# A change to a kernel

A Trainium2 kernel in Tile. Each change is traced through the code before it is run; then its result is given, and at the end why.

## The kernel

This version passes the check below.

~~~python
from contextlib import ExitStack
import concourse.bass as bass
import concourse.tile as tile
from concourse import mybir
from concourse._compat import with_exitstack
from concourse.masks import make_identity
F32 = mybir.dt.float32
F32R = mybir.dt.float32r
I32 = mybir.dt.int32
AF = mybir.ActivationFunctionType
ALU = mybir.AluOpType
AX = mybir.AxisListType
P = 128
EPS = 1e-5
@with_exitstack
def kernel_body(
    ctx: ExitStack,
    tc: tile.TileContext,
    x: bass.AP,
    Wq: bass.AP,
    Wk: bass.AP,
    Wv: bass.AP,
    Wg: bass.AP,
    Ws: bass.AP,
    Wo: bass.AP,
    g_norm: bass.AP,
    gate_w: bass.AP,
    up_w: bass.AP,
    down_w: bass.AP,
    gate_scale: bass.AP,
    up_scale: bass.AP,
    down_scale: bass.AP,
    out: bass.AP,
):
    nc = tc.nc
    B, T, D = x.shape
    DK = M = 64
    DV = 128
    H = Wq.shape[1] // DK
    FF = gate_w.shape[1]
    NT = T // P
    KC = D // P
    HG = 2
    NG = H // HG
    HM = HG * M
    HV = HG * DV
    TH = T // 2
    NH = NT * HG
    NFC = FF // P
    QSCALE = DK ** -0.5
    const = ctx.enter_context(tc.tile_pool(name="const", bufs=1))
    xpool = ctx.enter_context(tc.tile_pool(name="xpool", bufs=2))
    one = ctx.enter_context(tc.tile_pool(name="one", bufs=1))
    two = ctx.enter_context(tc.tile_pool(name="two", bufs=2))
    dram = ctx.enter_context(tc.tile_pool(name="dram", bufs=1, space=bass.MemoryType.DRAM))
    ps1 = ctx.enter_context(tc.tile_pool(name="ps1", bufs=1, space=bass.MemoryType.PSUM))
    ps2 = ctx.enter_context(tc.tile_pool(name="ps2", bufs=2, space=bass.MemoryType.PSUM))
    ps3 = ctx.enter_context(tc.tile_pool(name="ps3", bufs=3, space=bass.MemoryType.PSUM))
    turn = [0]
    held = {}
    def once(step):
        left = [step]
        def run():
            if left:
                left.pop()()
        return run
    def bank(name, n=None):
        if n is None:
            n = turn[0]
            turn[0] = (n + 1) % 3
        if n in held:
            held.pop(n)()
        return ps1.tile([P, 512], F32, tag=f"bank{n}", name=name)
    ident = const.tile([P, P], F32, tag="ident", name="ident")
    make_identity(nc, ident)
    tri = const.tile([P, P], F32, tag="tri", name="tri")
    nc.gpsimd.memset(tri, 1.0)
    nc.gpsimd.affine_select(
        out=tri,
        in_=tri,
        compare_op=ALU.is_ge,
        fill=0.0,
        base=0,
        pattern=[[1, P]],
        channel_multiplier=-1,
    )
    mhalf = const.tile([P, NH], F32, tag="mhalf", name="mhalf")
    nc.gpsimd.memset(mhalf, -0.5)
    QMAX = 464.0
    NS = 2 * NFC + 1
    srow = const.tile([NS, P], F32, tag="srow", name="srow")
    scol = const.tile([P, NS], F32, tag="scol", name="scol")
    gw = scol[:, 2 * NFC : NS]
    def load_scales():
        nc.gpsimd.dma_start(srow[0:NFC, :], gate_scale.rearrange("(c p) -> c p", p=P))
        nc.gpsimd.dma_start(srow[NFC : 2 * NFC, :], up_scale.rearrange("(c p) -> c p", p=P))
        nc.gpsimd.dma_start(srow[2 * NFC : NS, :], g_norm.rearrange("(c p) -> c p", p=P))
    def scale_columns():
        pt = bank("ps_scol")
        nc.tensor.transpose(pt[:, :NS], srow, ident[:NS, :NS])
        nc.vector.tensor_copy(scol, pt[:, :NS])
    DELTA = 2.0 ** -12
    UNDER = 1.0 - 2.0 ** -13
    MATRICES = {"s": (Ws, HM), "k": (Wk, HM), "q": (Wq, HM), "g": (Wg, HV), "v": (Wv, 2 * HV), "o": (Wo, D)}
    CHUNKS = {nm: HG if nm == "o" else KC for nm in MATRICES}
    wt = {}
    split = {}
    work = []
    pace = [1]
    def other(count=None):
        for _ in range(count or pace[0]):
            if work:
                work.pop(0)[1]()
    def piece():
        while work:
            name, run = work.pop(0)
            run()
            if not name.endswith("_"):
                break
    def need(key):
        while any(name == key for name, _ in work):
            other(1)
    RAW = 1024
    raw = {}
    to_fetch = []
    for g in range(NG):
        names = [nm for nm in MATRICES if nm != "v" or g % 2 == 1]
        if g == 0:
            names = "vo"
        for nm in names:
            n = g if nm != "v" else 0 if g == 0 else (g + 1) // 2
            if nm != "v" or n < NG // 2:
                parts = max(1, CHUNKS[nm] * MATRICES[nm][1] // RAW)
                to_fetch += [(nm, n, part, CHUNKS[nm] // parts) for part in range(parts)]
    fetched = [0]
    def fetch():
        if to_fetch:
            nm, g, part, chunks = to_fetch.pop(0)
            src, width = MATRICES[nm]
            tag = f"raw{fetched[0] % 2}"
            fetched[0] += 1
            w = one.tile([P, RAW], F32, tag=tag, name=f"raw_{nm}_{g}_{part}")[:, : chunks * width]
            if nm == "o":
                rows = src[g * HV : (g + 1) * HV, :]
            else:
                rows = src[part * chunks * P : (part + 1) * chunks * P, g * width : (g + 1) * width]
            nc.sync.dma_start(
                w.rearrange("p (c n) -> p c n", c=chunks), rows.rearrange("(c p) n -> p c n", p=P)
            )
            raw.setdefault((nm, g), []).append(w)
    def fetch_first():
        fetch()
        fetch()
        for tag, names in (("og", "sk"), ("oT", "q"), ("w_o", "g")):
            if names == "g":
                load_tokens(1, x)
            w = one.tile([P, 2, RAW // 2], F32, tag=tag, name=f"raw_{names}")
            for i, nm in enumerate(names):
                src, width = MATRICES[nm]
                to = w[:, i, :] if nm != "g" else w.rearrange("p i n -> p (i n)")
                nc.sync.dma_start(
                    to.rearrange("p (c n) -> p c n", c=KC),
                    src[:, :width].rearrange("(c p) n -> p c n", p=P),
                )
                raw[nm, 0] = [to]
    def load_matrix(nm, g, first):
        words = CHUNKS[nm] * MATRICES[nm][1]
        def begin():
            wt[nm] = one.tile([P, 3, words], F32R, tag=f"w_{nm}", name=f"w_{nm}_{g}")
        if not first:
            begin()
            nc.sync.dma_start(wt[nm].bitcast(F32), split[nm, g])
            return
        scale = QSCALE if nm == "q" else 1.0
        pieces = words // 512
        def source(n):
            per = min(pieces, RAW // 512)
            return raw[nm, g][n // per][:, n % per * 512 : (n % per + 1) * 512]
        def high(n):
            if n == 0:
                begin()
            w = wt[nm]
            nc.scalar.mul(w[:, 0, n * 512 : (n + 1) * 512], source(n), UNDER * scale)
        def rest(n):
            w = wt[nm]
            cols = slice(n * 512, (n + 1) * 512)
            hi, lo = w[:, 0, cols].bitcast(F32), w[:, 1, cols].bitcast(F32)
            if scale == 1.0:
                nc.vector.tensor_tensor(w[:, 1, cols], source(n), hi, ALU.subtract)
            else:
                nc.vector.scalar_tensor_tensor(
                    w[:, 1, cols], source(n), scale, hi, ALU.mult, ALU.subtract
                )
            nc.vector.scalar_tensor_tensor(w[:, 2, cols], hi, DELTA, lo, ALU.mult, ALU.subtract)
            if (n + 1) * 512 % RAW == 0 or n + 1 == pieces:
                if g > 0 or nm == "o":
                    fetch()
            if n + 1 == pieces:
                split[nm, g] = dram.tile(
                    [P, 3, words], F32, tag=f"split_{nm}_{g}", name=f"split_{nm}_{g}"
                )
                nc.sync.dma_start(split[nm, g], w.bitcast(F32))
        def step(n):
            if n + 1 < pieces:
                high(n + 1)
            rest(n)
        work.append((nm + "_", lambda: high(0)))
        work.extend((nm, lambda n=n: step(n)) for n in range(pieces))
    steps = []
    def turned():
        return bool(work) and work[0][0][:3] == "xs_"
    def next_step():
        if steps:
            steps.pop(0)()
    stream = [dram.tile([T, D], F32, tag=f"stream_{b}", name=f"stream_{b}") for b in range(B)]
    x1 = {}
    def load_tokens(b, source, pool=one, tag="tokens"):
        x1[b] = pool.tile([P, NT, D], F32, tag=tag, name=f"x1_{b}")
        nc.sync.dma_start(x1[b], source[b].rearrange("(n p) d -> p n d", p=P))
    unscaled = []
    def scale_low():
        while unscaled:
            lo = unscaled.pop(0)
            nc.scalar.mul(lo, lo.bitcast(F32), 1.0 / DELTA)
    xs = {}
    whole = []
    def layernorm(b, which, n_bank=None, between=None):
        src = x1[b]
        dst = []
        def begin():
            dst.extend(
                xpool.tile([P, KC, T], F32R, tag=f"xs{i}", name=f"xs{which}_{b}_{i}")
                for i in range(4 - which)
            )
            xs[b] = dst
        start = (b, which) == (0, 1)
        if start:
            begin()
            whole.append(one.tile([P, KC, T], F32, tag="y", name="xn_whole"))
        stats = two.tile([P, NT, 6], F32, tag="stats", name=f"stats{which}_{b}")
        mv = two.tile([P, NT, 2], F32, tag="mv", name=f"mv{which}_{b}")
        rstd = two.tile([P, NT], F32, tag="rstd", name=f"rstd{which}_{b}")
        xn, pts = {}, {}
        def measure(n):
            nc.vector.bn_stats(stats[:, n, :], src[:, n, :])
            nc.vector.bn_aggr(mv[:, n, :], stats[:, n, :])
            nc.vector.tensor_scalar_add(rstd[:, n : n + 1], mv[:, n, 1:2], EPS)
            nc.gpsimd.tensor_tensor(rstd[:, n : n + 1], rstd[:, n : n + 1], mhalf[:, n : n + 1], ALU.pow)
        def normalise(n):
            xn[n] = two.tile([P, D], F32, tag="xn", name=f"xn{which}_{b}_{n}")
            nc.vector.tensor_scalar(
                xn[n], src[:, n, :], mv[:, n, 0:1], rstd[:, n : n + 1], ALU.subtract, ALU.mult
            )
        def transposes(n):
            pt = bank(f"ps_xn{which}_{b}_{n}", n_bank).rearrange("p (c t) -> p c t", c=KC)
            for c in range(KC):
                nc.tensor.transpose(pt[:, c, :], xn[n][:, c * P : (c + 1) * P], ident)
            hi = dst[0][:, :, n * P : (n + 1) * P]
            if start:
                nc.scalar.copy(whole[0][:, :, n * P : (n + 1) * P], pt)
            elif which == 1:
                nc.scalar.mul(hi, pt, UNDER)
            else:
                nc.scalar.copy(hi, pt)
            pts[n] = pt
        def parts(n):
            cols = slice(n * P, (n + 1) * P)
            hi, lo = dst[0][:, :, cols].bitcast(F32), dst[1][:, :, cols]
            src = whole[0][:, :, cols] if start else pts[n]
            scale_low()
            nc.vector.tensor_tensor(lo, src, hi, ALU.subtract)
            if which == 1:
                nc.vector.scalar_tensor_tensor(
                    dst[2][:, :, cols], lo.bitcast(F32), -1.0 / DELTA, hi, ALU.mult, ALU.add
                )
                unscaled.append(lo)
                if n + 1 == NT:
                    work.insert(0, (f"xs_{b}", scale_low))
        def first_parts():
            for n in range(NT):
                cols = slice(n * P, (n + 1) * P)
                nc.scalar.mul(dst[0][:, :, cols], whole[0][:, :, cols], UNDER)
            return [(f"xs_{b}", lambda n=n: parts(n)) for n in range(NT)]
        if start:
            for n in range(NT):
                measure(n)
                if n > 0:
                    normalise(n - 1)
                    transposes(n - 1)
                if n == 2:
                    between()
            normalise(NT - 1)
            transposes(NT - 1)
            return first_parts
        key = f"xn{which}_{b}_"
        todo = [(key + "m", lambda n=n: measure(n)) for n in range(NT)]
        todo.insert(2, (key + "0", lambda: normalise(0)))
        todo.insert(4, (key + "1", lambda: normalise(1)))
        at = min([i for i, (name, _) in enumerate(work) if name == "round"], default=len(work))
        work[at:at] = todo
        def step(n):
            need(key + "m")
            need(key + str(n))
            transposes(n)
            run = once(lambda: parts(n))
            held[(turn[0] - 1) % 3 if n_bank is None else n_bank] = run
            at = 0
            while at < len(work) and work[at][0] == f"xs_{b}":
                at += 1
            work.insert(at, (f"xs_{b}", run))
            if n + 2 < NT:
                work.insert(at + 1, (key + str(n + 2), lambda: normalise(n + 2)))
        def transposing():
            begin()
            steps.extend(lambda n=n: step(n) for n in range(NT))
        return transposing
    BIG = 3.0e38
    rounded = [
        dram.tile([P, 3, D], F32, tag=f"rounded_{c}", name=f"rounded_{c}") for c in range(NFC)
    ]
    to_round = [(c, m) for c in range(NFC) for m in range(3)]
    staged = []
    pieces_in = []
    def stage():
        if to_round:
            c, m = to_round.pop(0)
            cols = slice(c * P, (c + 1) * P)
            if not pieces_in:
                pieces_in.extend(one.tile([P, 2, D], F32, tag=tag, name="qw") for tag in ("raw0", "qw"))
            at = (3 * c + m) % 4
            w = pieces_in[at // 2][:, at % 2, :]
            if m < 2:
                src = (gate_w, up_w)[m][:, cols].rearrange("(c p) n -> p c n", p=P)
                nc.sync.dma_start(w.rearrange("p (c n) -> p c n", n=P), src)
            else:
                nc.sync.dma_start(w, down_w[cols, :])
            staged.append((c, m, w))
    def quantize():
        got = {}
        def first():
            c, m, w = got["w"] = staged.pop(0)
            at = one.tile([P, 2, D], F32, tag="raw1", name=f"q_{c}_{m}")
            a, t = got["a"], got["t"] = at[:, 0, :], at[:, 1, :]
            nc.vector.tensor_scalar(t.bitcast(I32), w.bitcast(I32), 0x7FFFFFFF, None, ALU.bitwise_and)
            nc.vector.tensor_scalar(a.bitcast(I32), w.bitcast(I32), 0x7F800000, None, ALU.bitwise_and)
        def second():
            a, t = got["a"], got["t"]
            stage()
            nc.vector.tensor_scalar(t, t, QMAX, BIG, ALU.is_gt, ALU.mult)
            nc.vector.scalar_tensor_tensor(a, a, 2.0 ** -6, t, ALU.max, ALU.max)
        def third():
            (c, m, w), a, t = got["w"], got["a"], got["t"]
            nc.vector.scalar_tensor_tensor(t, a, 1.5 * 2.0 ** 20, w, ALU.mult, ALU.add)
            nc.vector.scalar_tensor_tensor(w, a, -1.5 * 2.0 ** 20, t, ALU.mult, ALU.add)
            nc.sync.dma_start(rounded[c][:, m, :], w)
        return [first, second, third]
    PLACES = (
        ["w_s", "w_k", "w_q", "w_v", "w_v", "w_v", "w_v", "w_g", "w_g", "xs2", "v", "xs2"]
    )
    SHARED = {"w_v": 4, "w_g": 2}
    fw = {}
    shared = {}
    def load_ffn(c):
        tag = PLACES[c]
        if tag in SHARED:
            if tag not in shared:
                w = one.tile([P, SHARED[tag], 3, D], F32R, tag=tag, name=f"wf_{c}")
                shared[tag] = [w[:, i] for i in range(SHARED[tag])]
            w = shared[tag].pop(0)
        else:
            pool = {"xs2": xpool, "v": two}.get(tag, one)
            w = pool.tile([P, 3, D], F32R, tag=tag, name=f"wf_{c}")
        nc.sync.dma_start(w.bitcast(F32), rounded[c])
        fw[c] = [w[:, i, :] for i in range(3)]
    def products(nm, c, col0, low):
        width = MATRICES[nm][1]
        return wt[nm][:, low, c * width + col0 : c * width + col0 + P]
    class Projection:
        def __init__(self, nm, b, col0, name):
            self.nm, self.b, self.col0, self.name = nm, b, col0, name
        def main(self, to):
            self.p = ps3.tile([P, T], F32, tag="proj", name=f"ps_{self.name}")
            for i in range(2):
                for c in range(KC):
                    nc.tensor.matmul(
                        self.p, products(self.nm, c, self.col0, i), xs[self.b][i][:, c, :],
                        start=(i == 0 and c == 0), stop=(i == 1 and c == KC - 1),
                    )
            self.to = to
            nc.scalar.mul(to, self.p, 1.0 + DELTA)
        def whole(self):
            p = ps3.tile([P, T], F32, tag="proj", name=f"ps_{self.name}")
            width = MATRICES[self.nm][1]
            for c in range(KC):
                at = c * width + self.col0
                nc.tensor.matmul(
                    p, raw[self.nm, 0][0][:, at : at + P], whole[0][:, c, :],
                    start=(c == 0), stop=(c == KC - 1),
                )
            return p
        def mixed(self):
            self.m = ps3.tile([P, T], F32, tag="proj", name=f"ps_{self.name}_m")
            for c in range(KC):
                nc.tensor.matmul(
                    self.m, products(self.nm, c, self.col0, 2), xs[self.b][2][:, c, :],
                    start=(c == 0), stop=(c == KC - 1),
                )
            nc.vector.tensor_tensor(self.to, self.to, self.m, ALU.subtract)
    def project(nm, b, name, to, between=None):
        if name == f"{nm}_0_0":
            p = Projection(nm, b, 0, name).whole()
            nc.scalar.mul(to, p, QSCALE if nm == "q" else 1.0)
            if between:
                between()
            return
        p = Projection(nm, b, 0, name)
        p.main(to)
        if between:
            between()
        p.mixed()
    def project_v(b, n, name, to):
        if name == f"v_0_0_{n}":
            p = ps3.tile([P, 2 * HV], F32, tag="proj", name=f"ps_{name}")
            for c in range(KC):
                w = raw["v", 0][c // 2].rearrange("p (c n) -> p c n", c=2)
                nc.tensor.matmul(
                    p, whole[0][:, c, n * P : (n + 1) * P], w[:, c % 2, :],
                    start=(c == 0), stop=(c == KC - 1),
                )
            nc.scalar.copy(to, p)
            return
        p = ps3.tile([P, 2 * HV], F32, tag="proj", name=f"ps_{name}")
        m = ps3.tile([P, 2 * HV], F32, tag="proj", name=f"ps_{name}_m")
        for dst, which in ((p, (0, 1)), (m, (2,))):
            for i in which:
                for c in range(KC):
                    nc.tensor.matmul(
                        dst,
                        xs[b][i][:, c, n * P : (n + 1) * P],
                        wt["v"][:, i, c * 2 * HV : (c + 1) * 2 * HV],
                        start=(i == which[0] and c == 0),
                        stop=(i == which[-1] and c == KC - 1),
                    )
            if dst is p:
                nc.scalar.mul(to, p, 1.0 + DELTA)
        nc.vector.tensor_tensor(to, to, m, ALU.subtract)
    def transpose_4(src, name, n_bank=None):
        pt = bank(name, n_bank).rearrange("p (n t) -> p n t", n=NT)
        for n in range(NT):
            s = src[:, n, :] if len(src.shape) == 3 else src[:, n * P : (n + 1) * P]
            nc.tensor.transpose(pt[:, n, :], s, ident)
        return pt
    def diagonal_blocks(lT, rT, name):
        if name[0] == "a":
            pa = [ps2.tile([P, T], F32, tag="acc", name=f"ps_{name}_{h}") for h in range(HG)]
        else:
            pa = [bank(f"ps_{name}_{h}") for h in range(HG)]
        pa = [p.rearrange("p (n t) -> p n t", n=NT) for p in pa]
        for n in range(NT):
            cols = slice(n * P, (n + 1) * P)
            for h in range(HG):
                rows = slice(h * M, (h + 1) * M)
                nc.tensor.matmul(pa[h][:, n, :], lT[rows, cols], rT[rows, cols], start=True, stop=True)
        blocks = []
        for h in range(HG):
            a = one.tile([P, NT, P], F32, tag=f"a{h}", name=f"{name}_{h}")
            nc.vector.tensor_tensor(a, pa[h], tri.unsqueeze(1).to_broadcast([P, NT, P]), ALU.mult)
            blocks.append(a)
        return blocks
    def states(left, right, right0, width, name):
        pt = bank(name)[:, : (NT - 1) * width].rearrange("p (n w) -> p n w", w=width)
        for n in range(NT - 1):
            for h in range(HG):
                nc.tensor.matmul(
                    pt[h * M : (h + 1) * M, n, :],
                    left[:, n, h * M : (h + 1) * M],
                    right[:, n, right0 + h * width : right0 + (h + 1) * width],
                    start=True,
                    stop=True,
                )
        return pt
    def add_up(state, pt):
        nc.vector.tensor_copy(state[:, 0, :], pt[:, 0, :])
        for n in range(1, NT - 1):
            nc.vector.tensor_tensor(state[:, n, :], pt[:, n, :], state[:, n - 1, :], ALU.add)
    both_v = {}
    class Heads:
        def __init__(self, g, b):
            self.u, self.g, self.b = f"{g}_{b}", g, b
            self.v0 = g % 2 * HV
            self.sg = []
            self.y = {}
        def slots(self):
            self.eT = one.tile([P, T], F32, tag="eT", name=f"eT_{self.u}")
            project("s", self.b, f"s_{self.u}", self.eT)
            nc.vector.tensor_scalar(self.eT, self.eT, 32.0, -32.0, ALU.min, ALU.max)
            nc.scalar.activation(self.eT, self.eT, AF.Exp)
            self.rzT = one.tile([P, T], F32, tag="rzT", name=f"rzT_{self.u}")
        def keys(self, between):
            self.kT = one.tile([P, T], F32, tag="kT", name=f"kT_{self.u}")
            project("k", self.b, f"k_{self.u}", self.kT, between)
        def queries(self, between):
            self.qT = one.tile([P, T], F32, tag="qT", name=f"qT_{self.u}")
            project("q", self.b, f"q_{self.u}", self.qT, between)
        def values(self, n):
            if n == 0:
                both_v[self.b] = two.tile([P, NT, 2 * HV], F32, tag="v", name=f"v_{self.u}")
            project_v(self.b, n, f"v_{self.u}_{n}", both_v[self.b][:, n, :])
        def running_sum(self):
            self.z = one.tile([P, T], F32, tag="th", name=f"z_{self.u}")
            nc.vector.tensor_tensor_scan(self.z, self.eT, self.eT, 0.0, ALU.add, ALU.max)
            nc.scalar.activation(self.rzT, self.z, AF.Ln)
            nc.scalar.activation(self.rzT, self.rzT, AF.Exp, scale=-1.0)
        def inverse(self):
            nc.vector.scalar_tensor_tensor(self.z, self.z, -1.0, self.rzT, ALU.mult, ALU.mult)
            nc.vector.scalar_tensor_tensor(self.rzT, self.z, 2.0, self.rzT, ALU.add, ALU.mult)
        def turn_e(self):
            pt = transpose_4(self.eT, f"ps_e_{self.u}")
            self.e = one.tile([P, NT, HM], F32, tag="e", name=f"e_{self.u}")
            nc.scalar.copy(self.e, pt)
        def turn_k(self):
            pt = transpose_4(self.kT, f"ps_kn_{self.u}")
            self.kn = one.tile([P, NT, HM], F32, tag="kn", name=f"kn_{self.u}")
            nc.scalar.copy(self.kn, pt)
        def key_states(self):
            pt = states(self.kn, self.e, 0, M, f"ps_sk_{self.u}")
            self.sk = one.tile([P, NT - 1, M], F32, tag="sk", name=f"sk_{self.u}")
            add_up(self.sk, pt)
        def query_key(self):
            self.a = diagonal_blocks(self.kT, self.qT, f"a_{self.u}")
        def slot_scores(self):
            pok = ps2.tile([P, T], F32, tag="acc", name=f"ps_ok_{self.u}")
            for n in range(1, NT):
                cols = slice(n * P, (n + 1) * P)
                for h in range(HG):
                    rows = slice(h * M, (h + 1) * M)
                    nc.tensor.matmul(
                        pok[rows, cols], self.sk[rows, n - 1, :], self.qT[rows, cols],
                        start=(n == 1), stop=False,
                    )
            for n in range(NT):
                for h in range(HG):
                    rows = slice(h * M, (h + 1) * M)
                    nc.tensor.matmul(
                        pok[rows, n * P : (n + 1) * P],
                        self.e[:, n, rows],
                        self.a[h][:, n, :],
                        start=False,
                        stop=(n == NT - 1),
                    )
            self.okT = one.tile([P, T], F32, tag="kn", name=f"okT_{self.u}")
            nc.vector.tensor_tensor(self.okT, pok, self.rzT, ALU.mult)
        def softmax(self):
            pt = transpose_4(self.okT, f"ps_okn_{self.u}")
            pt = pt.rearrange("p n (h m) -> p (n h) m", m=M)
            mx = two.tile([P, NH], F32, tag="mx", name=f"mx_{self.u}")
            nc.vector.tensor_reduce(mx, pt, AX.X, ALU.max)
            self.ok = one.tile([P, NH, M], F32, tag="ok", name=f"ok_{self.u}")
            nc.vector.tensor_tensor(
                self.ok, pt, mx.unsqueeze(2).to_broadcast([P, NH, M]), ALU.subtract
            )
        def softmax_exp(self):
            nc.scalar.activation(self.ok, self.ok, AF.Exp)
            self.sm = two.tile([P, NH], F32, tag="sm", name=f"sm_{self.u}")
        def softmax_sum(self):
            nc.vector.tensor_reduce(self.sm, self.ok, AX.X, ALU.add)
            nc.vector.scalar_tensor_tensor(self.sm, self.sm, EPS, self.sm, ALU.mult, ALU.mult)
        def value_states(self):
            pt = states(self.e, both_v[self.b], self.v0, DV, f"ps_sv_{self.u}")
            self.sv = one.tile([P, NT - 1, DV], F32, tag="sv", name=f"sv_{self.u}")
            add_up(self.sv, pt)
        def slot_weights(self):
            ok = self.ok.rearrange("p (n h) m -> p n (h m)", h=HG)
            pt = transpose_4(ok, f"ps_w_{self.u}")
            self.wT = one.tile([P, T], F32, tag="kn", name=f"wT_{self.u}")
            nc.vector.tensor_tensor(self.wT, pt.rearrange("p n t -> p (n t)"), self.rzT, ALU.mult)
        def weight_slot(self):
            self.bb = diagonal_blocks(self.eT, self.wT, f"b_{self.u}")
        def read_out(self):
            po = [
                ps2.tile([P, NT, DV], F32, tag="acc", name=f"ps_ov_{self.u}_{h}") for h in range(HG)
            ]
            for n in range(1, NT):
                for h in range(HG):
                    rows = slice(h * M, (h + 1) * M)
                    nc.tensor.matmul(
                        po[h][:, n, :],
                        self.wT[rows, n * P : (n + 1) * P],
                        self.sv[rows, n - 1, :],
                        start=(n == 1),
                        stop=False,
                    )
            for h in range(HG):
                for n in range(NT):
                    nc.tensor.matmul(
                        po[h][:, n, :],
                        self.bb[h][:, n, :],
                        both_v[self.b][:, n, self.v0 + h * DV : self.v0 + (h + 1) * DV],
                        start=False,
                        stop=(n == NT - 1),
                    )
            self.og = one.tile([P, HG, NT, DV], F32, tag="og", name=f"og_{self.u}")
            rs = two.tile([P, HG, NT], F32, tag="rs", name=f"rs_{self.u}")
            for h in range(HG):
                nc.scalar.activation(self.og[:, h], po[h], AF.Square)
                nc.vector.tensor_reduce(rs[:, h, :], self.og[:, h], AX.X, ALU.add)
            nc.vector.scalar_tensor_tensor(
                rs, rs, 1.0 / DV, self.sm.rearrange("p (n h) -> p h n", h=HG), ALU.mult, ALU.add
            )
            nc.gpsimd.tensor_tensor(rs, rs, mhalf.rearrange("p (h n) -> p h n", h=HG), ALU.pow)
            self.po, self.rs = po, rs
        def scale_output(self):
            nc.vector.tensor_tensor(
                self.og[:, 0], self.po[0], self.rs[:, 0].unsqueeze(2).to_broadcast([P, NT, DV]), ALU.mult
            )
        def scale_other(self):
            for n in range(NT):
                nc.scalar.activation(
                    self.og[:, 1, n, :], self.po[1][:, n, :], AF.Copy, scale=self.rs[:, 1, n : n + 1]
                )
        def gate_main(self, h):
            self.sg.append(one.tile([P, T], F32, tag=f"sg{h}", name=f"sg_{self.u}_{h}"))
            self.pg = Projection("g", self.b, h * DV, f"g_{self.u}_{h}")
            if self.u == "0_0":
                nc.scalar.copy(self.sg[h], self.pg.whole())
            else:
                self.pg.main(self.sg[h])
        def gate_mixed(self, h):
            self.pg.mixed()
        def gate_silu(self, h):
            nc.scalar.activation(self.sg[h], self.sg[h], AF.Silu)
        def turn_output(self, h, n_bank=None):
            if h == 0:
                self.oT = one.tile([P, 3, HG, T], F32R, tag="oT", name=f"oT_{self.u}")
            pt = transpose_4(self.og[:, h], f"ps_oT_{self.u}_{h}", n_bank)
            nc.vector.scalar_tensor_tensor(
                self.sg[h], pt.rearrange("p n t -> p (n t)"), gw, self.sg[h],
                ALU.mult, ALU.mult,
            )
        def high_output(self, h):
            nc.scalar.mul(self.oT[:, 0, h, :], self.sg[h], UNDER)
        def split_output(self, h):
            hi, lo, less = (self.oT[:, i, h, :] for i in range(3))
            nc.vector.tensor_tensor(lo, self.sg[h], hi.bitcast(F32), ALU.subtract)
            nc.vector.scalar_tensor_tensor(
                less, lo.bitcast(F32), -1.0 / DELTA, hi.bitcast(F32), ALU.mult, ALU.add
            )
        def low_output(self, h):
            lo = self.oT[:, 1, h, :]
            nc.scalar.mul(lo, lo.bitcast(F32), 1.0 / DELTA)
        def project_output(self, n):
            name = f"ps_o_{self.u}_{n}"
            p = ps3.tile([P, D], F32, tag="proj", name=name)
            m = ps3.tile([P, D], F32, tag="proj", name=name + "_m")
            for dst, which in ((p, (0, 1)), (m, (2,))):
                for i in which:
                    for h in range(HG):
                        nc.tensor.matmul(
                            dst,
                            self.oT[:, i, h, n * P : (n + 1) * P],
                            wt["o"][:, i, h * D : (h + 1) * D],
                            start=(i == which[0] and h == 0),
                            stop=(i == which[-1] and h == HG - 1),
                        )
            if n == 0:
                self.y_all = one.tile([P, NT, D], F32, tag="y", name=f"y_{self.u}")
            y = self.y_all[:, n, :]
            nc.scalar.mul(y, p, 1.0 + DELTA)
            self.y[n] = y, m
        def add_output(self, n):
            y, m = self.y.pop(n)
            nc.vector.tensor_tensor(y, y, m, ALU.subtract)
            nc.gpsimd.dma_start(stream[self.b][n * P : (n + 1) * P, :], y, accum_op=ALU.add)
    def exp_and_log():
        nc.scalar.preload_act_table_set("natural_log_exp_and_others")
    def first_unit():
        X = Heads(0, 0)
        def between():
            for nm in "skqv":
                load_matrix(nm, 0, True)
            for item in [item for item in work if item[0] in ("s_", "k_", "q_")]:
                work.remove(item)
                item[1]()
            X.values(0)
        parts = layernorm(0, 1, between=between)
        for _ in range(7):
            piece()
        transposing = layernorm(1, 1)
        X.values(1)
        work.extend(parts())
        load_matrix("g", 0, True)
        other(3)
        X.slots()
        other(1)
        X.keys(X.running_sum)
        other(2)
        X.queries(None)
        X.turn_e()
        X.turn_k()
        other(2)
        X.values(2)
        other(1)
        X.key_states()
        X.inverse()
        X.values(3)
        fetch()
        fetch()
        load_matrix("o", 0, True)
        other(1)
        transposing()
        next_step()
        other(2)
        X.query_key()
        next_step()
        other(3)
        X.gate_main(0)
        piece()
        X.slot_scores()
        X.value_states()
        next_step()
        next_step()
        X.softmax()
        X.softmax_exp()
        other(2)
        X.gate_main(1)
        X.slot_weights()
        X.gate_silu(0)
        X.gate_silu(1)
        exp_and_log()
        X.weight_slot()
        X.softmax_sum()
        need("xs_0")
        piece()
        X.read_out()
        return X
    def attention(g, b, before, load, gated):
        X = Heads(g, b)
        even = g % 2 == 0
        small = other if even or b > 1 or pace[0] > 1 else piece
        def output(n):
            before.project_output(n)
            before.add_output(n)
        def early_step():
            if not any(name.endswith("_m") for name, _ in work):
                next_step()
        need(f"xs_{b}")
        need("s")
        X.slots()
        load("s")
        if not even:
            early_step()
        before.scale_output()
        need("k")
        def running_sum():
            before.scale_other()
            X.running_sum()
            small()
        X.keys(running_sum)
        load("k")
        if not even:
            early_step()
        need("q")
        X.queries(other if even or turned() else None)
        load("q")
        X.turn_e()
        if even:
            X.turn_k()
            next_step()
            if turned():
                other(1)
            need("v")
            X.values(0)
            X.values(1)
            before.turn_output(0)
            before.high_output(0)
            before.turn_output(1)
            before.high_output(1)
            X.key_states()
            X.inverse()
            X.query_key()
            other()
            X.values(2)
            before.split_output(0)
            before.low_output(0)
            other()
            next_step()
            X.values(3)
            before.split_output(1)
            before.low_output(1)
            other()
            next_step()
        else:
            before.turn_output(0)
            X.turn_k()
            before.turn_output(1)
            before.high_output(0)
            before.high_output(1)
            X.query_key()
            X.key_states()
            before.split_output(0)
            before.split_output(1)
            X.inverse()
            if work and work[0][0] == "o":
                other()
        need("g")
        X.gate_main(0)
        if not even:
            before.low_output(0)
            before.low_output(1)
        X.gate_mixed(0)
        if even:
            other()
            next_step()
        elif work and work[0][0] == "o":
            other()
        X.gate_main(1)
        X.gate_mixed(1)
        load("g")
        if even:
            load("v")
        gated()
        X.gate_silu(0)
        X.gate_silu(1)
        exp_and_log()
        X.slot_scores()
        X.value_states()
        X.softmax()
        if not turned():
            small()
        need("o")
        before.project_output(0)
        X.softmax_exp()
        before.add_output(0)
        before.project_output(1)
        X.slot_weights()
        before.add_output(1)
        X.softmax_sum()
        next_step()
        output(2)
        output(3)
        load("o")
        X.weight_slot()
        small()
        if even or b > 1 or steps:
            other()
        next_step()
        X.read_out()
        return X
    def project_split(w, b, name):
        pp = ps3.tile([P, T], F32, tag="proj", name=name)
        for c in range(KC):
            for k in range(2):
                nc.tensor.matmul(
                    pp,
                    w[:, c * P : (c + 1) * P],
                    xs[b][k][:, c, :],
                    start=(c == 0 and k == 0),
                    stop=(c == KC - 1 and k == 1),
                )
        return pp
    KEPT = 3
    def ffn_hidden(b, c):
        u = f"{b}_{c}"
        gs = scol[:, c : c + 1]
        us = scol[:, NFC + c : NFC + c + 1]
        pg = project_split(fw[c][0], b, f"ps_fg_{u}")
        act = one.tile([P, T], F32, tag=("th", "kn")[c % 2], name=f"act_{u}")
        nc.scalar.activation(act, pg, AF.Silu, scale=gs)
        pu = project_split(fw[c][1], b, f"ps_fu_{u}")
        h = one.tile([P, T], F32, tag=("a0", "a1")[c % 2], name=f"h_{u}")
        nc.vector.scalar_tensor_tensor(h, pu, us, act, ALU.mult, ALU.mult)
        at = c - NFC + KEPT if b == B - 1 else -1
        tag = ("w_o", "og", "oT")[at] if at >= 0 else ("raw0", "raw1")[c % 2]
        both = one.tile([P, 2, T], F32R, tag=tag, name=f"both_{u}")
        hi, lo = both[:, 0, :], both[:, 1, :]
        nc.scalar.copy(hi, h)
        nc.vector.tensor_tensor(lo, h, hi.bitcast(F32), ALU.subtract)
        return hi, lo
    def ffn_down(b, chunks, sums, dsc):
        def end(n):
            y = two.tile([P, D], F32, tag="xn", name=f"y_{b}_{n}")
            nc.vector.tensor_tensor(y, sums[n], dsc, ALU.mult)
            nc.vector.tensor_tensor(x1[b][:, n, :], x1[b][:, n, :], y, ALU.add)
            nc.sync.dma_start(out[b, n * P : (n + 1) * P, :], x1[b][:, n, :])
        def product(n, chunk):
            c, parts = chunk
            for k in range(2):
                nc.tensor.matmul(
                    sums[n],
                    parts[k][:, n * P : (n + 1) * P],
                    fw[c][2],
                    start=(c == 0 and k == 0),
                    stop=(c == NFC - 1 and k == 1),
                )
        for ns in ((2, 3), (0,), (1,)):
            for n in ns:
                for chunk in chunks[:-1]:
                    product(n, chunk)
            for n in ns:
                product(n, chunks[-1])
                if chunks[-1][0] == NFC - 1:
                    end(n)
    EVERY = {
        mybir.EngineType.PE,
        mybir.EngineType.DVE,
        mybir.EngineType.Activation,
        mybir.EngineType.Pool,
        mybir.EngineType.SP,
    }
    with tc.manual_schedule(engines=EVERY):
        blocks = x[0].rearrange("(n p) d -> p n d", p=P)
        x1[0] = two.tile([P, NT, D], F32, tag="v", name="x1_0")
        for n in range(NT):
            nc.sync.dma_start(x1[0][:, n, :], blocks[:, n, :])
        exp_and_log()
        fetch_first()
        for b in range(2):
            nc.sync.dma_start(stream[b], x[b])
        load_scales()
        units = [(g, b) for b0 in range(0, B, 2) for g in range(NG) for b in (b0, b0 + 1)]
        before = first_unit()
        scale_columns()
        to_come = [3 * NFC]
        transposing = []
        for i, (g, b) in enumerate(units[1:], 1):
            def load(nm):
                after = (i + 1 + 2 * (nm == "v")) // 2 * 2
                if b == B - 1 and after == len(units):
                    for c, tag in enumerate(PLACES):
                        if tag == f"w_{nm}":
                            load_ffn(c)
                elif nm == "o":
                    if b % 2 == 0:
                        load_matrix("o", g, i < len(units) // 2)
                elif b % 2 == 1 and after < len(units):
                    n = units[after][0]
                    load_matrix(nm, n // 2 if nm == "v" else n, after < len(units) // 2)
            def gated():
                pace[0] = 1 + (pace[0] > 1 and i > 1)
                if g == NG - 2 and b % 2 == 1:
                    transposing[:] = [layernorm(*((2, 1) if b == 1 else (0, 2)))]
                elif g == NG - 1 and b % 2 == 0:
                    transposing[0]()
                elif (g, b) == (NG - 1, 1):
                    need("xs_2")
                    transposing[0] = layernorm(3, 1)
            if (g, b) == (NG // 2, 0):
                for later in (2, 3):
                    nc.sync.dma_start(stream[later], x[later])
            if (g, b) == (NG - 2, 0):
                load_tokens(2, x)
            if (g, b) == (NG - 2, 2):
                load_tokens(0, stream)
            if (g, b) == (0, 2):
                transposing[0]()
                assert not to_fetch
                for _ in range(3):
                    stage()
            if b > 1:
                for _ in range(min(0 if units[i] == (0, 2) else 2 if g % 2 else 4 if b == 2 else 3, to_come[0])):
                    work += [("round", f) for f in quantize()]
                    to_come[0] -= 1
            pace[0] = 2 if i == 1 or (g, b) in ((0, 2), (NG - 1, 0), (NG - 1, 2)) else 1
            if g % 2:
                if not turned():
                    piece()
                while work and work[0][0][:2] in ("xs", "xn") and b % 2:
                    other(1)
                if (g, b) == (NG - 1, 1):
                    load_tokens(3, x)
            else:
                other(1)
                other(1)
            before = attention(g, b, before, load, gated)
        dsc = one.tile([P, D], F32, tag="qT", name="dsc")
        nc.sync.dma_start(dsc, down_scale.partition_broadcast(P))
        while work:
            other()
        assert not to_round and not staged
        for c in range(NFC):
            if c not in fw:
                load_ffn(c)
        assert not work and not steps
        prev, kept = None, []
        for b in range(B):
            need(f"xs_{b}")
            for c in range(NFC):
                if c > 1:
                    other(2)
                h = ffn_hidden(b, c)
                if b == 0 and c == 0:
                    before.scale_output()
                    before.scale_other()
                if b == 0 and 0 < c < 3:
                    before.turn_output(c - 1, 2)
                    before.high_output(c - 1)
                    before.split_output(c - 1)
                    before.low_output(c - 1)
                if b == 0 and 2 < c < 3 + NT:
                    before.project_output(c - 3)
                    before.add_output(c - 3)
                if c == 1 and b + 1 < B:
                    load_tokens(b + 1, stream, *((two, "v"), (one, "tokens"), (one, "y"))[b])
                if c == 2 and b + 1 < B:
                    layernorm(b + 1, 2, 2)()
                if prev is not None:
                    pb, pc, parts = prev
                    if pc == 0:
                        sums = [
                            ps2.tile([P, D], F32, tag="acc", name=f"ps_fd_{pb}_{n}") for n in range(2)
                        ]
                        sums += [bank(f"ps_fe_{pb}_{n}", n) for n in range(2)]
                    if pb == B - 1 and pc >= NFC - KEPT:
                        kept.append((pc, parts))
                    else:
                        ffn_down(pb, [(pc, parts)], sums, dsc)
                if c > 5:
                    next_step()
                prev = (b, c, h)
        ffn_down(B - 1, kept + [(c, h)], sums, dsc)
_INS = [
    "L0_attn_hidden_states",
    "L0_attn_Wq",
    "L0_attn_Wk",
    "L0_attn_Wv",
    "L0_attn_Wg",
    "L0_attn_Ws",
    "L0_attn_Wo",
    "L0_attn_g_norm_weight",
    "L0_ffn_gate_w",
    "L0_ffn_up_w",
    "L0_ffn_down_w",
    "L0_ffn_gate_scale",
    "L0_ffn_up_scale",
    "L0_ffn_down_scale",
]
_OUTS = [((4, 512, 512), "float32")]
def kernel(**inputs):
    import numpy as _np
    import concourse.bacc as _bacc
    import concourse.tile as _tile
    from concourse import mybir as _mybir
    from concourse.bass_utils import run_bass_kernel_spmd as _run
    nc = _bacc.Bacc("TRN2", target_bir_lowering=False, num_devices=1)
    arrays, args = {}, []
    for name in _INS:
        a = _np.ascontiguousarray(inputs[name])
        arrays[f"in_{name}_dram"] = a
        args.append(nc.dram_tensor(f"in_{name}_dram", a.shape, _mybir.dt.from_np(a.dtype), kind="ExternalInput").ap())
    for i, (shape, dtype) in enumerate(_OUTS):
        dt = _mybir.dt.from_np(_np.dtype(dtype))
        args.append(nc.dram_tensor(f"out_{i}_dram", shape, dt, kind="ExternalOutput").ap())
    with _tile.TileContext(nc) as tc:
        kernel_body(tc, *args)
    r = _run(nc, [arrays], core_ids=[0])
    got = tuple(r.results[0][f"out_{i}_dram"] for i in range(len(_OUTS)))
    return got[0]
~~~

## The check

Each version is built for the chip and then run in the instruction-level simulator with its race detector on. The run must end, and the outputs must be finite and agree with the reference within bounds. A version can fail by a data race, a semaphore race, a deadlock, NaN or inf, wrong values, a read of memory that it has not written, or a refusal by the build. The simulator fills memory that was never written with NaN and refuses most reads of bytes that still belong to an earlier tile. Tile gives a tile its slot at its first write; tiles of one tag take their slots in the order in which the code first writes them, while other ready work may be reordered; a deadlock over slots is found when the kernel is built. The race detector takes semaphore waits and drains, with what follows from them, as order. Queue order serves between TensorE's matmuls and transposes, except in the row-tile case below; on another engine it does not order a compute instruction's write after an earlier compute instruction's read, whatever the distance. It also counts as data races, when nothing orders them, two engines on one PSUM bank and 32-partition quadrant, reads included; two matmuls from different row tiles of one tiling mode into one bank and quadrant; and two Pool instructions in which different Q7 cores both read or both write the same 16 partitions, the cores being counted from each operand's start partition. A wait on an engine's compute instruction covers its earlier compute instructions. Most reads of SBUF or PSUM bytes last written under another tensor's name are refused, padding included.

## Change 1, to the kernel above

~~~diff
--- before.py
+++ after.py
@@ -651,7 +651,7 @@
         def project_output(self, n):
             name = f"ps_o_{self.u}_{n}"
             p = ps3.tile([P, D], F32, tag="proj", name=name)
-            m = ps3.tile([P, D], F32, tag="proj", name=name + "_m")
+            m = bank(name + "_m") if n == 2 else ps3.tile([P, D], F32, tag="proj", name=name + "_m")
             for dst, which in ((p, (0, 1)), (m, (2,))):
                 for i in which:
                     for h in range(HG):
@@ -714,16 +714,16 @@
         next_step()
         other(3)
         X.gate_main(0)
-        piece()
         X.slot_scores()
         X.value_states()
         next_step()
         next_step()
         X.softmax()
         X.softmax_exp()
-        other(2)
+        other(1)
         X.gate_main(1)
         X.slot_weights()
+        other(1)
         X.gate_silu(0)
         X.gate_silu(1)
         exp_and_log()
@@ -731,12 +731,14 @@
         X.softmax_sum()
         need("xs_0")
         piece()
+        piece()
         X.read_out()
         return X
     def attention(g, b, before, load, gated):
         X = Heads(g, b)
         even = g % 2 == 0
         small = other if even or b > 1 or pace[0] > 1 else piece
+        first = pace[0] > 1 and even and b == 1
         def output(n):
             before.project_output(n)
             before.add_output(n)
@@ -754,7 +756,10 @@
         def running_sum():
             before.scale_other()
             X.running_sum()
-            small()
+            if first:
+                other(1)
+            else:
+                small()
         X.keys(running_sum)
         load("k")
         if not even:
@@ -781,14 +786,12 @@
             other()
             X.values(2)
             before.split_output(0)
-            before.low_output(0)
+            next_step()
+            other()
+            X.values(3)
             other()
             next_step()
-            X.values(3)
             before.split_output(1)
-            before.low_output(1)
-            other()
-            next_step()
         else:
             before.turn_output(0)
             X.turn_k()
@@ -804,9 +807,8 @@
                 other()
         need("g")
         X.gate_main(0)
-        if not even:
-            before.low_output(0)
-            before.low_output(1)
+        before.low_output(0)
+        before.low_output(1)
         X.gate_mixed(0)
         if even:
             other()
@@ -837,13 +839,15 @@
         X.softmax_sum()
         next_step()
         output(2)
+        small()
         output(3)
         load("o")
         X.weight_slot()
-        small()
         if even or b > 1 or steps:
             other()
         next_step()
+        if turned():
+            other(1)
         X.read_out()
         return X
     def project_split(w, b, name):
~~~

### Trace

**Step 1. Hunks, in order.**
- `project_output`: for n == 2, `m` moves from `ps3` tag "proj" (3 slots) to `bank(name + "_m")`, which is `ps1` tag "bank0/1/2" with bufs=1, taken by rotation through `turn`.
- `first_unit`: a `piece()` before `slot_scores` goes; `other(2)` becomes `other(1)`, with another `other(1)` after `slot_weights`; a second `piece()` comes before `read_out`. Touches the `work` queue only.
- `attention`: `first` is computed from `pace`, `even` and `b`; `running_sum` may run `other(1)` in place of `small()`.
- Even branch: `values(3)`, `next_step`, `other` and `split_output(1)` are reordered, and `low_output` leaves for after `gate_main(0)`. Touches `oT`, `v`, "proj" and banks through steps.
- After `gate_main(0)`: `low_output` runs in both parities.
- Tail: `small()` moves between `output(2)` and `output(3)`; `if turned(): other(1)` is added before `read_out`.

**Step 2. The new operand of `project_output`.** `ps1.tile([P, 512], F32, ...)` is [128, 512] fp32, 2048 bytes per partition, one bank. D is 512, so `m` keeps its shape. The group `which == (2,)` opens with `start=(i == 2 and h == 0)` and stops at h == 1, so every column is written before `add_output` reads it. That reader is VectorE with `y` in SBUF and `m` in PSUM: one PSUM input, which is legal. Shape and engine close here. Slot life does not yet.

**Step 3. Who else uses these tags during attention?** `bank()` also runs `held.pop(n)()`, so a pending `parts` that still reads the bank's old tile is emitted first. Inside attention every bank tile has its readers emitted shortly after: `turn_output` reads at once, `weight_slot` multiplies by `tri` at once, `states` is followed by `add_up`. In `output(2)`, `add_output(2)` follows directly and pops the pair. The following bank user waits on that subtract, which depends on nothing behind it. In the attention loop the new tile closes.

**Step 4. The other caller, in the FFN loop.** `if b == 0 and 2 < c < 3 + NT: before.project_output(c - 3)` runs n == 2 at b = 0, c = 5. Are banks 0 to 2 free there? At c = 1, with `prev == (0, 0, ...)`, `sums += [bank(f"ps_fe_{pb}_{n}", n) for n in range(2)]` makes sums[2] from bank0 and sums[3] from bank1. `ffn_down` writes them at once, since ns begins with `(2, 3)`. They accumulate until pc == NFC − 1, where `end(n)` makes the last read. That is reached at b = 1, c = 0. At c = 5, banks 0 and 1 are therefore both taken by open sums and only bank 2 can serve. The older callers there say so explicitly: `before.turn_output(c - 1, 2)` and `layernorm(b + 1, 2, 2)`. The new call passes no `n`, so `turn[0]` decides.

**Step 5. Sizes needed for the count.** B = 4 and T = D = 512. `Wq.shape[1]` is not printed, but the asserts bound NG. Each FFN pass with a layernorm needs four `next_step()` calls under `c > 5`, so NFC is at least 10; `PLACES` has 12 entries, so NFC is at most 12. `assert not to_round and not staged` needs 3·NFC quantize rounds, at least 30. The rounds per unit with b > 1 are 0 for (0,2), 3 for (0,3), 2 for each odd g and b, and 4 + 3 for each later even g. With NG even, that is 3 + 4·NG/2 + 7·(NG/2 − 1): 18 for NG = 4, 29 for NG = 6, 40 for NG = 8. So NG is at least 8; with NFC = 12 the need is 36 and NG = 8 fits. A larger NG is not excluded by these asserts, but 8 heads pairs (H = 16) is the close fit.

**Step 6. Counting `bank` calls without `n`.** Each one advances `turn` by 1 mod 3.
- First unit: `turn_e` 1, `turn_k` 1, `key_states` 1, `value_states` 1, `softmax` 1, `slot_weights` 1, `weight_slot` 2 (names begin with "b"). Total 8. `query_key` uses `ps2`.
- `scale_columns`: 1.
- Layernorms with `n_bank` None: (0,1), (1,1), (2,1), (3,1), (0,2), four transposes each. Total 20.
- Each `attention`: the same 8, plus two `turn_output` of `before`, plus now one for `project_output(2)`. Total 11.

Units number 4·NG = 32, so `attention` runs 31 times: 341. The sum is 8 + 1 + 20 + 341 = 370, and 370 mod 3 = 1. Explicit calls in the FFN do not move `turn`, because the update stands under `if n is None`. At c = 5, then, `turn[0]` is 1.

**Step 7. What the call does.** `bank("ps_o_7_3_2_m")` takes tag "bank1", whose single slot holds sums[3], first written at c = 1. Tile gives the slot to `m` at its first write, a TensorE matmul at c = 5. That write needs sums[3] released, hence `end(3)` of pb = 0. `end(3)` needs the products for pc = 4 to 11, which are issued after this matmul. `tc.manual_schedule(engines=EVERY)` covers the PE, so these stay in code order; the Trainium skill also has matmuls start and complete in program order. The matmul waits on a release that only later matmuls on its own queue can cause. Nothing in `held` rescues it: it holds layernorm parts, not sums.

**Step 8. Remaining places, briefly.** `low_output` now follows `gate_main(0)` in even units, but still precedes `before.project_output(0)`, the first reader of `oT[:, 1]`, and comes after `split_output`, the reader of the unscaled low part. `split_output(1)` reads `before.sg[1]` ahead of `X.gate_main(1)`, which takes that tag. `need("xs_0")` and `need("o")` still guard their readers, so the moved `piece` and `other` calls change timing of queued work only. No earlier failure shows in these.

**Step 9. Weighing.** The forecast is a slot cycle on "bank1" at b = 0, c = 5, found when the kernel is built. It rests on the count landing on 0 or 1, not 2; the inferred NG = 8 gives 1. The remaining doubt is that inference.

Verdict before the run: it deadlocks (chance of passing: 8 in 100).

### Result

The version deadlocked.

~~~text
DeadlockException: Deadlock detected!
Tile ps_o_7_3_2_m_11855 (needed by I-11860, InstMatmult from kernel.py::658) is waiting for a slot of tag 'bank1' of pool 'ps1' (bufs=1); all of that tag's slots are held by ps_fe_0_1_11663.
If the tiles on a line above must be live at the same time, raise bufs= for their tag or give some of them another tag.
  line 1057, in kernel: with _tile.TileContext(nc) as tc:
~~~

## Trying a fix

Step 7 found this fault: ps_o_7_3_2_m, needed by I-11860, wants the one slot of bank1 while ps_fe_0_1_11663, which is sums[3], holds it. The FFN call needs an explicit bank 2, like its neighbours; attention can keep the rotation.

~~~diff
--- before.py
+++ after.py
@@ -649,8 +649,8 @@
             lo = self.oT[:, 1, h, :]
             nc.scalar.mul(lo, lo.bitcast(F32), 1.0 / DELTA)
-        def project_output(self, n):
+        def project_output(self, n, n_bank=None):
             name = f"ps_o_{self.u}_{n}"
             p = ps3.tile([P, D], F32, tag="proj", name=name)
-            m = bank(name + "_m") if n == 2 else ps3.tile([P, D], F32, tag="proj", name=name + "_m")
+            m = bank(name + "_m", n_bank) if n == 2 else ps3.tile([P, D], F32, tag="proj", name=name + "_m")
             for dst, which in ((p, (0, 1)), (m, (2,))):
                 for i in which:
@@ -1002,5 +1002,5 @@
                     before.low_output(c - 1)
                 if b == 0 and 2 < c < 3 + NT:
-                    before.project_output(c - 3)
+                    before.project_output(c - 3, 2)
                     before.add_output(c - 3)
                 if c == 1 and b + 1 < B:
~~~

At c = 5 the earlier bank 2 tiles come from turn_output, and their readers are already emitted. The layernorm steps that use bank 2 start only under c > 5, after add_output has read m. No slot or space is added. The build reached this call in manual order, so earlier slots closed; the remaining risk is a race or a wrong value in the moved queue work. Chance of passing: 90 in 100.

The patched version passed the check.

The pass confirms that the explicit bank 2 removes the cycle in the FFN loop; it was not run on a chip. The patch cures the fault and keeps the whole change, attention's rotation included. The later layernorm steps on bank 2 wait for this tile's last read, which `add_output` emits before them. "needs an explicit bank 2" is too strong: `ps3`, the FFN call's place before the change, is free of that cycle too. No run tested the moved queue calls alone.

## Why change 1 failed

The deciding rule, from the code and the deadlock message: a tile cannot take the only slot of its tag while the holder's last use needs work that follows the tile's first write on its own queue in the fixed order. Before change 1, `m` always came from `ps3`, tag "proj", so this method never met the open sums in `ps1`. The rotation is harmless in `attention`, where no sums are open.

On a chip. The build stops while the instructions are being ordered, so no program exists and nothing reaches a chip.

The trace in hindsight. Steps 4, 6 and 7 decided the case, and the recount of step 6 agrees. The round totals of step 5 for NG = 4, 6 and 8 also hold, but it gave no reason for "With NG even": by the printed rounds alone NG = 7 gives 36. Step 7's "pc = 4 to 11" takes NFC = 12, which the bounds 10 to 12 allow but do not settle. The tile's name settles that the last g is 7, so NG = 8. Step 8's moved calls stay in the patched version, which passed, and that closes them for the check.

To carry over. When a change moves a tile in a shared method to a rotating single-slot tag, list every caller of the method, and at each one count the rotation and see which slots long-lived tiles hold, and whether their last use comes later in a fixed order.
